# A change to a kernel

A Trainium2 kernel in raw Bass for eight cores. Each change is traced through the code before it is run; then its result is given, and at the end why.

## The inputs

From the reference program:

~~~python
kernel_name = 'mk_seq_postln_d1_jaxref_1024_7bf56a'
~~~

The reference program's inputs, by name, type and shape, before any split over the cores:

~~~text
L0_attn_h: float32 [8, 4096, 1024]
L0_attn_W_dkv: float32 [1024, 128]
L0_attn_b_dkv: float32 [128]
L0_attn_W_dq: float32 [1024, 128]
L0_attn_b_dq: float32 [128]
L0_attn_W_uk: float32 [128, 768]
L0_attn_b_uk: float32 [768]
L0_attn_W_uv: float32 [128, 1024]
L0_attn_b_uv: float32 [1024]
L0_attn_W_uq: float32 [128, 768]
L0_attn_b_uq: float32 [768]
L0_attn_W_qr: float32 [128, 256]
L0_attn_b_qr: float32 [256]
L0_attn_W_kr: float32 [1024, 256]
L0_attn_b_kr: float32 [256]
L0_attn_W_o: float32 [1024, 1024]
L0_attn_b_o: float32 [1024]
L0_ffn_kernel: float32 [1024, 1024]
L0_ffn_bias: float32 [1024]
L0_ffn_a: float32 [1024, 16]
L0_ffn_b: float32 [16, 1024]
~~~

## The kernel

This version passes the check below. Parts that the changes do not touch are left out, as marked.

~~~python
import numpy as np
import ml_dtypes
import concourse.bass as bass
import concourse.mybir as mybir
from concourse.bass_utils import run_bass_kernel_spmd
from contextlib import ExitStack
F32 = mybir.dt.float32
BF16 = mybir.dt.bfloat16
AF = mybir.ActivationFunctionType
ALU = mybir.AluOpType
AX = mybir.AxisListType
bfdt = ml_dtypes.bfloat16
D = 1024
H = 16
NP = H // 2
RANK = 16
MAGIC = 12582912.0
def _host_layout(inp, S):
# ... lines 19 to 54 left out
    cosT = np.zeros((128, S), f32)
    sinT = np.zeros((128, S), f32)
# ... lines 57 to 61 left out
    def rows(W):
        n = W.shape[1]
        return W.reshape(8, 128, n).transpose(1, 0, 2).reshape(128, 8 * n)
    small = np.concatenate(
        [np.asarray(inp["L0_attn_b_dkv"], f32).reshape(128, 1),
# ... lines 67 to 72 stand in the diff
        ident=np.eye(128, dtype=f32).astype(bfdt),
        b_uv=np.asarray(inp["L0_attn_b_uv"], f32).reshape(1, 1024),
        b_o=np.asarray(inp["L0_attn_b_o"], f32).reshape(1, 1024),
        b_ffn=np.asarray(inp["L0_ffn_bias"], f32).reshape(1, 1024),
        Wdkv_l=rows(np.asarray(inp["L0_attn_W_dkv"], f32)),
        Wdq_l=rows(np.asarray(inp["L0_attn_W_dq"], f32)),
# ... lines 79 to 85 stand in the diff
    "ld_ht0", "ld_ht1", "ld_ht2", "ld_ht3", "ld_tabk0", "ld_tabk1", "ld_h0", "ld_tabq", "st_cq0", "st_cq1",
    "st_rk0", "st_rk1",
    "ld_krot0", "ld_krot1", "ld_cq", "st_rqa", "st_rqc",
    "ld_qr0", "ld_qr1", "ld_qr2", "ld_qr3", "ld_qr4", "ld_qr5", "ld_qr6", "ld_qr7",
    "ld_rec", "st_wo", "st_wf", "ld_wj0", "ld_wj1", "st_max", "ld_max",
    "ld_wo0", "ld_wo1", "ld_wo2", "ld_wo3", "ld_wf0", "ld_wf1", "ld_wf2", "ld_wf3", "ld_wfk",
    "ld_x0", "ld_x1", "st_x0", "st_x1", "st_out0", "st_out1",
# ... lines 93 to 102 stand in the diff
    NKC = S // 128
    NSP = S // 512
    NPAIR = NQT * NP
    NG = NPAIR * NKC
    TU = NP * NKC
    LAST = NQT - 1
    nc = bass.Bass("TRN2", target_bir_lowering=False)
    dr = {}
    def din(name, shape, dt=F32):
        dr[name] = nc.dram_tensor(name, list(shape), dt, kind="ExternalInput").ap()
    din("h", (S, D))
    din("hG", (NSP, 128, 4096))
    din("Wdkv_l", (128, 1024))
    din("Wdq_l", (128, 1024))
    din("Wq_cat", (128, 1024))
    din("Wk_cat", (128, 1024))
    din("Wqr_jm", (128, 256))
    din("Wkr_l", (128, 2048))
# ... lines 121 to 127 stand in the diff
    din("ident", (128, 128), BF16)
    din("small", (128, 6 + 2 * NP))
    din("b_uv", (1, 1024))
    din("b_o", (1, 1024))
    din("b_ffn", (1, 1024))
    out_d = nc.dram_tensor("out", [S, D], F32, kind="ExternalOutput").ap()
    def scratch(name, shape, dt):
        return nc.dram_tensor(name, list(shape), dt, kind="Internal").ap()
# ... lines 136 to 142 left out
    sbt = nc.alloc_sbuf_tensor
    Ksb = sbt("Ksb", [128, NP * S], BF16)
    Vsb = sbt("Vsb", [128, NKC * 1024], BF16)
    Qsb = sbt("Qsb", [128, NP * 512], BF16)
    Psb = sbt("Psb", [128, 4096], BF16)
    osb = sbt("osb", [128, 2 * NP * 512], BF16)
    wbuf = sbt("wbuf", [128, 8192], BF16)
    X = sbt("X", [128, 2048], F32)
# ... lines 151 to 157 stand in the diff
    ident_sb = sbt("ident_sb", [128, 128], BF16)
    ones_sb = sbt("ones_sb", [128, 32], BF16)
    cq_sb = sbt("cq_sb", [128, 512], BF16)
    cos_sb = sbt("cos_sb", [128, 512], BF16)
    sin_sb = sbt("sin_sb", [128, 512], BF16)
    qra = sbt("qra", [128, 512], BF16)
    qrs = sbt("qrs", [128, 512], BF16)
# ... lines 165 to 171 stand in the diff
    bqr_sb, bkr_sb = small_sb[:, 2 + 2 * NP:4 + 2 * NP], small_sb[:, 4 + 2 * NP:6 + 2 * NP]
    eps_sb = sbt("eps_sb", [128, 1], F32)
    bns = sbt("bns", [128, 12], F32)
    mv = sbt("mv", [128, 2], F32)
    vare = sbt("vare", [128, 1], F32)
    half_sb = sbt("half_sb", [128, 1], F32)
    rstd = sbt("rstd", [128, 1], F32)
    gmax = sbt("gmax", [128, 9], F32)
    scl = sbt("scl", [128, 3], F32)
    wjs = sbt("wjs", [128, 4 * 32], F32)
    assert nc.sbuf_bytes_remaining >= 0
    PS = nc.alloc_psum_tensor("PS", [128, 4096], F32)
    PSb = PS.ap().bitcast(BF16)
    def bank(b):
        return PS[:, 512 * b:512 * (b + 1)]
    def Xh(n, half):
        return X[:, 1024 * (n % 2) + 512 * half:1024 * (n % 2) + 512 * (half + 1)]
    def Xt(n):
        return X[:, 1024 * (n % 2):1024 * (n % 2 + 1)]
# ... lines 191 to 193 left out
    def osb_tok(qt, sub, c):
        o = 4096 * (qt % 2) + 512 * c + 128 * sub
        return osb[:, o:o + 128]
# ... lines 197 to 205 left out
    cqst = (x1b[:, 0:512], x1b[:, 512:1024])
# ... lines 207 to 209 left out
    kra = (Vsb[:, v_last:v_last + 512], rbcb[:, 0:512])
    krc = (Vsb[:, v_last + 512:v_last + 1024], rec.ap().bitcast(BF16))
# ... lines 212 to 215 left out
    def cq_stores(s):
        return s // 2 if s % 2 == 0 else s // 2 + 1
    KsbF = Ksb.ap().bitcast(F32)
# ... lines 219 to 225 stand in the diff
             for k in ((0, 2) if NSP > 4 else (0, 2, 4))][:10]
    q0_steps = [("qr", 0, 0), ("qr", 0, 1)] + [("qp", 0, p) for p in range(NP)]
    events = []
    def at(tile, t, st):
        events.append((tile * 256 + t, len(events), st))
    when_q7 = 4
    for T in range(NQT):
# ... lines 233 to 244 stand in the diff
            for k in range(2):
                seq.append((106, ("qr", nx, k)))
            seq.append((112, ("qp", nx, 0)))
            seq.append((112, ("qp", nx, 1)))
        if tail:
            seq.append((114, ("tr", qt, 3)))
        if more:
# ... lines 252 to 271 stand in the diff
            for k in range(5):
                at(T, e + 1 + 2 * k, ("rope", nx, k))
            at(T, e + 13, ("rs", nx))
            for p in range(7):
                at(T, max(when["qp", nx, p] + 1, e + 20), ("qs", nx, p))
# ... lines 277 to 291 stand in the diff
        t = 16 + 7 * j if j < 8 else 96 + 10 * (j - 8)
        at(0, t, ("wj", j))
        at(0, (16 + 7 * (j - 2) if j < 10 else 96 + 10 * (j - 10)) + 2 if j >= 2 else 0.5, ("wl", j))
    at(0, 82, ("ws", 0))
    for c in range(4):
        at(0, 12 + 14 * c, ("wo", -1, c))
        at(0, 24 + 14 * c, ("wos", c))
    events.sort()
    bg_at = {}
    misc_no = {}
    n_misc = 0
    for k in range(2):
        misc_no["qr", 0, k] = n_misc
        n_misc += 1
    for p in range(NP):
        misc_no["qp", 0, p] = n_misc
        n_misc += 1
    for tm, _, st in events:
        g = int(tm) // 256 * TU + int((tm % 256) * TU / 256)
# ... lines 311 to 321 stand in the diff
    ep_at = {}
    for P in range(NPAIR):
        for k, off in enumerate((1, 2, 3, 4, 5, 5, 5 + max(1, NKC // 4 - 1))):
            ep_at.setdefault(min((P + 1) * NKC + off, NG), []).append((P, k))
    with ExitStack() as ctx:
        sem = {n: ctx.enter_context(nc.semaphore(n)) for n in SEMS}
# ... lines 328 to 332 left out
        st_cq = (sem["st_cq0"], sem["st_cq1"])
        ld_qr = [sem["ld_qr%d" % p] for p in range(8)]
        ld_wj = (sem["ld_wj0"], sem["ld_wj1"])
        ld_wo = [sem["ld_wo%d" % c] for c in range(4)]
        ld_wf = [sem["ld_wf%d" % c] for c in range(4)]
# ... lines 338 to 342 left out
        def _(sp):
            sp.dma_start(out=small_sb[:, :], in_=dr["small"]).then_inc(sem["ld_small"], 16)
            sp.dma_start(out=ident_sb[:, :], in_=dr["ident"]).then_inc(sem["ld_small"], 16)
# ... lines 346 to 350 left out
            def q_step(st):
                qt, par = st[1], st[1] % 2
                tau = 512 * qt
                if st[0] == "ql":
                    if qt:
                        sp.wait_ge(st_cq[par], 16 * cq_stores(qt))
                        sp.wait_ge(sem["mm_misc"], misc_no["qp", qt - 1, 7] + 1)
# ... lines 358 to 364 left out
                if st[0] == "rs":
                    sp.wait_ge(sem["ev_misc"], misc_no["qr", qt, 1] + 1)
# ... lines 367 to 371 left out
                if st[0] == "qs":
# ... lines 373 to 375 left out
                    sp.wait_ge(sem["ev_misc"], misc_no["qp", qt, p] + 1)
# ... lines 377 to 396 left out
            for s in range(NSP):
# ... lines 398 to 406 left out
                if s:
                    sp.wait_ge(sem["ev_cq"], s + 1)
                    sp.dma_start(out=cq_scr[:, tau:tau + 512], in_=cqst[s % 2]
                                 ).then_inc(st_cq[s % 2], 16)
# ... lines 411 to 423 left out
            def ep_step(P, k):
                if k == 5:
                    sp.wait_ge(sem["rec_done"], 4 * (P + 1))
                    if P:
                        sp.wait_ge(sem["nrm_done"], P)
# ... lines 429 to 435 left out
                                ).then_inc(sem["ld_rec"], 16)
            def tail_step(st):
                if st[0] == "xl":
# ... lines 439 to 445 stand in the diff
                    else:
                        sp.wait_ge(st_out[n % 2], 16 * (2 * ((n - 2) // 8) + (n - 2) % 4 // 2 + 1))
                    if ph == 1:
                        src = dr["h"][512 * qt + 128 * sub:512 * qt + 128 * (sub + 1), :]
# ... lines 450 to 452 left out
                    sp.dma_start(out=Xt(n), in_=src).then_inc(ld_x[n % 2], 16)
                if st[0] == "ap":
                    qt, ph, sub = st[1:]
                    n = ln_no(qt, ph, sub)
                    sp.wait_ge(sem["ln_dve"], 4 * n + 4)
                    if ph == 1:
                        sp.dma_start(out=x1_scr[128 * sub:128 * (sub + 1), :], in_=Xt(n)
                                     ).then_inc(st_x[n % 2], 16)
                    else:
                        sp.dma_start(out=out_d[512 * qt + 128 * sub:512 * qt + 128 * (sub + 1), :],
                                     in_=Xt(n)).then_inc(st_out[n % 2], 16)
                if st[0] == "wos":
                    c = st[1]
                    sp.wait_ge(ld_wo[c], 16)
                    sp.dma_start(out=wo_p[:, 2048 * c:2048 * (c + 1)],
                                 in_=wbuf[:, 2048 * c:2048 * (c + 1)]).then_inc(sem["st_wo"], 16)
# ... lines 469 to 475 stand in the diff
                        sp.wait_ge(sem["mm_kr"], 2 * NSP)
                        sp.wait_ge(sem["mm_cq"], NSP)
                    sp.dma_start(out=Xt(j), in_=dr["W_ffn"][128 * (j % 8):128 * (j % 8 + 1), :]
                                 ).then_inc(ld_wj[j % 2], 16)
                if st[0] == "ws":
                    sp.wait_ge(sem["wscl"], 1)
                    sp.dma_start(out=max_scr[0:1, :], in_=gmax[:, 8:9]).then_inc(sem["st_max"], 16)
# ... lines 483 to 491 stand in the diff
                for P, k in ep_at.get(g, ()):
                    ep_step(P, k)
                for st in bg_at.get(g, ()):
# ... lines 495 to 498 left out
                if g == wfk_at:
                    sp.wait_ge(sem["s_done"], wfk_at)
                    for c in range(4):
                        sp.wait_ge(sem["st_wf"], 128)
                        sp.dma_start(out=wfk[:, 2048 * c:2048 * (c + 1)],
# ... lines 504 to 517 left out
            sp.wait_ge(st_out[0], 16 * 2 * LAST)
            sp.wait_ge(st_out[1], 16 * 2 * LAST)
            sp.wait_ge(sem["st_end"], 16 * 8)
        @block.gpsimd
        def _(gp):
            def load_h(s):
# ... lines 524 to 528 left out
                for k in range(2):
                    gp.dma_start(
                        out=hTb[b][:, 2048 * k:2048 * (k + 1)],
                        in_=dr["hG"][s][:, 2048 * k:2048 * (k + 1)]
                    ).then_inc(sem["ld_h0"] if s == 0 and k == 0 else ld_ht[b], 16)
            gp.dma_start(out=wdkv_sb, in_=dr["Wdkv_l"]).then_inc(sem["ld_wdkv"], 16)
            load_h(0)
            gp.dma_start(out=wkr_sb, in_=dr["Wkr_l"]).then_inc(sem["ld_wkr"], 16)
            gp.dma_start(out=wdq_sb, in_=dr["Wdq_l"]).then_inc(sem["ld_wdq"], 16)
            load_h(1)
            gp.dma_start(out=wk_sb, in_=dr["Wk_cat"]).then_inc(sem["ld_wk"], 16)
            gp.dma_start(out=wuv_sb, in_=dr["W_uv"]).then_inc(sem["ld_wuv"], 16)
            gp.dma_start(out=buv_sb, in_=dr["b_uv"].partition_broadcast(128)
                         ).then_inc(sem["ld_buv"], 16)
            gp.dma_start(out=wq_sb[:, :], in_=dr["Wq_cat"]).then_inc(sem["ld_wq"], 16)
# ... lines 544 to 554 stand in the diff
            gp.wait_ge(sem["rope_k"], 5 * NSP)
            gp.dma_start(out=bo_sb[:, :], in_=dr["b_o"].partition_broadcast(128)
                         ).then_inc(sem["ld_tail"], 16)
            gp.dma_start(out=bf_sb[:, :], in_=dr["b_ffn"].partition_broadcast(128)
                         ).then_inc(sem["ld_tail"], 16)
            def tail_step(st):
                if st[0] == "xl":
                    qt, ph, sub = st[1:]
                    n = ln_no(qt, ph, sub)
                    if n == 0:
                        gp.wait_ge(sem["ld_tail"], 64)
                    gp.wait_ge(ld_x[n % 2], 16 * (n // 2 + 1))
                    gp.tensor_tensor(Xt(n), Xt(n), (bo_sb if ph == 1 else bf_sb)[:, :], op=ALU.add
                                     ).then_inc(sem["bias_in"], 1)
# ... lines 569 to 575 stand in the diff
                    gp.wait_ge(sem["ln_rstd"], 2 * n + 1)
                    gp.tensor_tensor(rstd[:, :], vare[:, :], half_sb[:, :], op=ALU.pow
                                     ).then_inc(sem["ln_rstd"], 1)
                if st[0] == "ap" and st[2] == 1:
                    qt, ph, sub = st[1:]
                    n = ln_no(qt, ph, sub)
                    gp.wait_ge(sem["ln_dve"], 4 * n + 4)
                    if n == 0:
                        gp.wait_ge(sem["st_wf"], 128)
                    elif sub:
                        gp.wait_ge(sem["mm_misc"], misc_no["tr", qt, sub - 1] + 1)
                    else:
                        gp.wait_ge(sem["mm_misc"], misc_no["tr", qt - 1, 3] + 1)
                    gp.tensor_copy(x1b[:, :], Xt(n)).then_inc(sem["x1b_done"], 1)
                if st[0] == "wo":
                    qt, c = st[1:]
                    if qt < 0:
                        gp.wait_ge(sem["mm_cq"], NSP)
                        gp.dma_start(
                            out=wbuf[:, 2048 * c:2048 * (c + 1)].rearrange("p (j k) -> p j k", k=1024),
# ... lines 596 to 616 stand in the diff
                gp.tensor_tensor(XE[i], XE[i], bo_sb[:, :], op=ALU.add).then_inc(sem["bias_e"], 1)
            for i in range(4):
                gp.wait_ge(sem["x1_e"], i + 1)
                gp.tensor_tensor(XE[i], XE[i], bf_sb[:, :], op=ALU.add).then_inc(sem["bias_e"], 1)
        @block.tensor
        def _(pe):
            def q_step(st):
                qt = st[1]
                n = misc_no[st]
                out = bank(7) if qt else bank(1)
                if st[0] == "qr":
# ... lines 628 to 633 left out
                    if n:
                        pe.wait_ge(sem["ev_misc"], n)
                    pe.matmul(out, wqr_sb[:, 128 * blk:128 * (blk + 1)], cq_sb[:, :]
                              ).then_inc(sem["mm_misc"], 1)
                if st[0] == "qp":
                    p = st[2]
                    pe.wait_ge(sem["ev_misc"], n)
                    pe.matmul(out, wq_sb[:, 128 * p:128 * (p + 1)], cq_sb[:, :]
                              ).then_inc(sem["mm_misc"], 1)
# ... lines 643 to 656 left out
            def kr_cq_mm(s, n):
# ... lines 658 to 669 left out
                else:
                    if n == 16 and s == 0:
                        pe.wait_ge(sem["ld_wdq"], 16)
                    if n == 16 and s:
                        pe.wait_ge(sem["ev_cq"], s)
                        done = sum(1 for a, _ in q0_at if a <= s)
                        pe.wait_ge(sem["ev_misc"], done)
# ... lines 677 to 680 left out
            def kv_mm(s, k):
# ... lines 682 to 694 left out
                pe.matmul(bank(6 + half), ckv[:, 128 * i:128 * (i + 1)],
                          wuv_sb[:, 512 * half:512 * (half + 1)]).then_inc(sem["mm_v"], 1)
            for s in range(NSP + 1):
                if s < NSP:
                    ckv_mm(s)
                for k in range(8):
# ... lines 701 to 705 left out
                    if s < NSP:
                        for n in range(3 * k, 3 * k + 3):
                            kr_cq_mm(s, n)
# ... lines 709 to 726 stand in the diff
                    pe.wait_ge(sem["ev_misc"], misc_no[st])
                    pe.wait_ge(sem["x1b_done"], 4 * qt + sub + 1)
                    for c in range(8):
# ... lines 730 to 757 stand in the diff
                if g == 0:
                    pe.wait_ge(sem["ev_ckv"], NSP)
                    pe.wait_ge(sem["ev_cq"], NSP)
                    pe.wait_ge(sem["ev_kr"], 2 * NSP)
                    pe.wait_ge(sem["ev_misc"], 10)
# ... lines 763 to 769 left out
                for hh in range(2):
                    rows = slice(64 * hh, 64 * (hh + 1))
# ... lines 772 to 776 left out
            def values(g):
                P, p = g // NKC, (g // NKC) % NP
                b0 = 2048 + 512 * (P % 2)
                first, last = g % NKC == 0, g % NKC == NKC - 2
                if g == 0:
                    pe.wait_ge(sem["ev_kn"], 8 * NSP)
                    pe.wait_ge(sem["ev_v"], 8 * NSP)
                if first and P >= 2:
                    pe.wait_ge(sem["nrm_done"], P - 1)
                for u in (g, g + 1):
                    pe.wait_ge(sem["exp_done"], u + 1)
                    p0 = 1024 * (u % 4)
                    for j in range(4):
                        v0 = 1024 * (u % NKC) + 128 * p + 32 * j
                        pe.matmul(PS[32 * j:32 * (j + 1), b0:b0 + 512], Vsb[:, v0:v0 + 32],
# ... lines 792 to 798 stand in the diff
                    for j in range(4):
                        p0 = 1024 * (u % 4) + 256 * j
                        m = pe.matmul(PS[32 * j:32 * (j + 1), 3072:3328], ones_sb[:, :],
                                      Psb[:, p0:p0 + 256], start=first and u == g,
                                      stop=last and u > g)
                m.then_inc(sem["pv_done"], 2)
            for g in range(NG):
# ... lines 806 to 808 left out
                for st in bg_at.get(g, ()):
                    if st[0] in ("qr", "qp"):
# ... lines 811 to 814 left out
            pe.wait_ge(sem["exp_done"], NG)
            pe.wait_ge(sem["ev_misc"], n_misc)
            for i in range(4):
                for half in range(2):
                    for c in range(8):
                        if i == 0 and half == 0:
                            pe.wait_ge(sem["nrm_done"], NP * LAST + c + 1)
                            if c % 2 == 0:
                                pe.wait_ge(ld_wo[c // 2], 16 * (LAST + 1))
                        m = pe.matmul(bank(2 * i + half), osb_tok(LAST, i, c),
                                      wbuf[:, 1024 * c + 512 * half:1024 * c + 512 * (half + 1)],
                                      start=(c == 0), stop=(c == 7))
                    m.then_inc(sem["mm_oe"], 1)
            def turn(i):
                pe.wait_ge(sem["x1b_e"], i + 1)
                pe.wait_ge(sem["add_e"], 2 * i + 2)
                for c in range(8):
# ... lines 832 to 862 stand in the diff
        def _(act):
            def kr_evac(s, blk):
# ... lines 865 to 867 left out
                act.activation((krc if blk else kra)[s % 2], bank(2 + blk), AF.Identity,
                               bias=bkr_sb[:, blk:blk + 1]).then_inc(sem["ev_kr"], 1)
            for s in range(NSP + 1):
                if s == 0:
                    act.wait_ge(sem["ld_small"], 32)
                if s < NSP:
# ... lines 874 to 876 left out
                    act.activation(ckv_sb[s % 2], bank(0), AF.Identity, bias=bdkv_sb[:, 0:1]
                                   ).then_inc(sem["ev_ckv"], 1)
                for k in range(8):
                    if s:
                        t0 = S * k + 512 * (s - 1)
                        act.wait_ge(sem["mm_kn"], 8 * (s - 1) + k + 1)
                        act.activation(Ksb[:, t0:t0 + 512], bank(4 + k % 2), AF.Identity,
                                       bias=bkc_sb[:, k:k + 1]).then_inc(sem["ev_kn"], 1)
                    if s < NSP and k == 2:
                        kr_evac(s, 0)
                    if s < NSP and k == 5:
                        kr_evac(s, 1)
                if s < NSP:
                    act.wait_ge(sem["mm_cq"], s + 1)
                    if s >= 3:
                        act.wait_ge(st_cq[s % 2], 16 * cq_stores(s - 2))
                    act.activation(cqst[s % 2] if s else cq_sb[:, :], bank(1), AF.Identity,
                                   bias=bdq_sb[:, 0:1]).then_inc(sem["ev_cq"], 1)
            for g in range(NG):
                act.wait_ge(sem["s_done"], g + 1)
# ... lines 897 to 903 stand in the diff
                               PS[:, 1024 * (g % 2):1024 * (g % 2 + 1)],
                               AF.Exp, scale=0.125).then_inc(sem["exp_done"], 1)
            cell = [wjs[:, 32 * i:32 * (i + 1)] for i in range(4)]
            def inv_std(i, ph):
                c0 = 16 * ph
                n = 4 * ph + i
                act.wait_ge(sem["mv_e"], n + 1)
# ... lines 911 to 915 left out
            for i in range(5):
                if i < 4:
                    inv_std(i, 0)
                    act.wait_ge(sem["nb_e"], i + 1)
                    act.activation(x1be[i], XE[i], AF.Identity, bias=cell[i][:, 14:15],
                                   scale=cell[i][:, 15:16]).then_inc(sem["x1b_e"], 1)
                if i >= 1:
                    act.wait_ge(sem["tr_e"], i)
                    act.activation(osb_sub(LAST, i - 1),
                                   PSb[:, 2048 * (i - 1):2048 * (i - 1) + 1024].rearrange(
                                       "p (c t) -> p c t", t=128), AF.Copy
                                   ).then_inc(sem["x1t_e"], 1)
            for i in range(4):
                inv_std(i, 1)
                act.wait_ge(sem["nb_e"], 4 + i + 1)
# ... lines 931 to 936 left out
        def _(dve):
# ... lines 938 to 940 left out
            def rot_mult(a, sw, cos, sin, name, n0):
                dve.wait_ge(sem[name], n0 + 2)
                dve.tensor_tensor(a, a, cos, op=ALU.mult).then_inc(sem[name], 1)
                dve.tensor_tensor(sw, sw, sin, op=ALU.mult).then_inc(sem[name], 1)
            def rot_add(a, sw, name, n0):
                dve.wait_ge(sem[name], n0 + 4)
                dve.tensor_tensor(a, a, sw, op=ALU.add).then_inc(sem[name], 1)
            def q_step(st):
                qt = st[1]
                if st[0] == "qr":
                    blk = st[2]
                    dve.wait_ge(sem["mm_misc"], misc_no[st] + 1)
# ... lines 953 to 956 left out
                    dve.tensor_scalar((qrc if blk else qra)[:, :], bank(7 if qt else 1), bqr_sb[:, blk:blk + 1],
                                      None, op0=ALU.add).then_inc(sem["ev_misc"], 1)
                if st[0] == "rope":
                    k = st[2]
                    if k == 0:
                        dve.wait_ge(sem["ld_tabq"], 32 * (qt + 1))
                        dve.wait_ge(sem["ev_misc"], misc_no["qr", qt, 0] + 1)
# ... lines 964 to 977 left out
                if st[0] == "qp":
                    p = st[2]
                    dve.wait_ge(sem["mm_misc"], misc_no[st] + 1)
                    if qt:
                        dve.wait_ge(sem["s_done"], ((qt - 1) * NP + p + 1) * NKC)
                    dve.tensor_scalar(Qsb[:, 512 * p:512 * (p + 1)], bank(7 if qt else 1), bqc_sb[:, p:p + 1],
                                      None, op0=ALU.add).then_inc(sem["ev_misc"], 1)
            def v_evac(s, k):
# ... lines 986 to 988 left out
                if s == NSP - 1 and k == 0:
                    dve.wait_ge(st_rk[0], 32 * (NSP // 2))
# ... lines 991 to 1015 left out
            def ep_step(P, k):
                qt, p = P // NP, P % NP
                if k == 0:
                    dve.wait_ge(sem["pv_done"], (P + 1) * NKC)
                    if P:
                        dve.wait_ge(sem["ld_rec"], 128 * P)
                    dve.tensor_copy(rec[:, :], PS[:, 3072:3328]).then_inc(sem["den_free"], 1)
                if 1 <= k <= 4:
                    if k == 1:
                        dve.wait_ge(sem["den_free"], P + 1)
                    cols = slice(64 * (k - 1), 64 * k)
                    dve.reciprocal(rec[:, cols], rec[:, cols]).then_inc(sem["rec_done"], 1)
# ... lines 1028 to 1034 stand in the diff
                dve.wait_ge(sem["ln_dve"], 4 * n + half)
                dve.bn_stats(bns[:, 6 * half:6 * (half + 1)], Xh(n, half)).then_inc(sem["ln_dve"], 1)
                if half:
# ... lines 1038 to 1044 stand in the diff
                    dve.wait_ge(sem["mm_misc"], m + 1)
                    dve.wait_ge(sem["bias_in"], n + 1)
                    dve.tensor_tensor(Xh(n, half), bank(7), Xh(n, half), op=ALU.add
                                      ).then_inc(sem["ev_misc"], 1)
                    dve.wait_ge(sem["ev_misc"], m + 1)
                    stats(n, half)
                if st[0] == "ap":
                    n = ln_no(*st[1:])
                    dve.wait_ge(sem["ln_rstd"], 2 * n + 2)
                    dve.tensor_scalar(Xt(n), Xt(n), mv[:, 0:1], rstd[:, 0:1], op0=ALU.subtract,
                                      op1=ALU.mult).then_inc(sem["ln_dve"], 1)
                if st[0] == "tr":
                    qt, sub = st[1:]
                    dve.wait_ge(sem["mm_misc"], misc_no[st] + 1)
# ... lines 1059 to 1070 stand in the diff
                    if j < 8:
                        dve.tensor_reduce(gmax[:, j:j + 1], Xt(j), axis=AX.X, op=ALU.max,
                                          apply_absolute_value=True).then_inc(sem["wj_free"], 1)
                    if j == 7:
                        dve.wait_ge(sem["wj_free"], 8)
                        dve.tensor_reduce(gmax[:, 8:9], gmax[:, 0:8], axis=AX.X, op=ALU.max
                                          ).then_inc(sem["wscl"], 1)
                    if j >= 8:
                        dve.wait_ge(sem["wscl"], 4)
# ... lines 1080 to 1092 stand in the diff
                                      ).then_inc(sem["wscl"], 1)
                    dve.wait_ge(sem["wscl"], 2)
                    dve.tensor_scalar(scl[:, 1:2], scl[:, 0:1], float(np.float32(1.0 / 7.0)), None,
                                      op0=ALU.mult).then_inc(sem["wscl"], 1)
                    dve.wait_ge(sem["wscl"], 3)
                    dve.reciprocal(scl[:, 2:3], scl[:, 1:2]).then_inc(sem["wscl"], 1)
            for g in range(NG + 1):
                for P, k in ep_at.get(g, ()):
                    ep_step(P, k)
                for st in bg_at.get(g, ()):
                    if st[0] in ("qr", "qp", "rope"):
# ... lines 1104 to 1107 left out
            def add_stats(i, ph):
                c0 = 16 * ph
                for half in range(2):
                    n = 8 * ph + 2 * i + half
                    hs = slice(512 * half, 512 * (half + 1))
                    dve.wait_ge(sem["mm_fe" if ph else "mm_oe"], 2 * i + half + 1)
                    dve.wait_ge(sem["bias_e"], 4 * ph + i + 1)
                    dve.tensor_tensor(XE[i][:, hs], bank(2 * i + half), XE[i][:, hs], op=ALU.add
                                      ).then_inc(sem["add_e"], 1)
                    dve.wait_ge(sem["add_e"], add_no[ph, i, half] + 1)
                    dve.bn_stats(cell[i][:, c0 + 6 * half:c0 + 6 * (half + 1)], XE[i][:, hs]
                                 ).then_inc(sem["bn_e"], 1)
                dve.wait_ge(sem["bn_e"], 2 * (4 * ph + i) + 2)
                dve.bn_aggr(cell[i][:, c0 + 12:c0 + 14], cell[i][:, c0:c0 + 12]
                            ).then_inc(sem["mv_e"], 1)
            add_no = {}
            def neg_mean(i, ph):
                c0 = 16 * ph
                n = 4 * ph + i
                dve.wait_ge(sem["lnr_e"], 2 * n + 2)
                dve.wait_ge(sem["mv_e"], n + 1)
                dve.tensor_scalar(cell[i][:, c0 + 14:c0 + 15], cell[i][:, c0 + 12:c0 + 13],
                                  cell[i][:, c0 + 15:c0 + 16], -1.0, op0=ALU.mult, op1=ALU.mult
                                  ).then_inc(sem["nb_e"], 1)
            def norm1(i):
# ... lines 1133 to 1148 stand in the diff
                    for half in range(2):
                        add_no[st[2], st[1], half] = n_add
                        n_add += 1
            for st in order:
                if st[0] == "a":
                    add_stats(st[1], st[2])
                if st[0] == "b":
# ... lines 1156 to 1163 stand in the diff
    B, S, _ = h_all.shape
    const = _host_layout(inputs, S)
    nc = build_program(S)
    shared = {k: np.ascontiguousarray(v) for k, v in const.items()}
    in_maps = []
    for c in range(B):
# ... lines 1170 to 1173 left out
        in_maps.append(m)
    res = run_bass_kernel_spmd(nc, in_maps, core_ids=list(range(B)))
    out = np.stack([np.asarray(r["out"]) for r in res.results], axis=0)
    return out.astype(np.float32)
~~~

## The check

Each version is built for the chip and then run in the instruction-level simulator with its race detector on. The run must end, and the outputs must be finite and agree with the reference within bounds. A version can fail by a data race, a semaphore race, a deadlock, NaN or inf, wrong values, a read of memory that it has not written, or a refusal by the build. The simulator fills memory that was never written with NaN and refuses most reads of bytes that still belong to an earlier tile.

## Change 1, to the kernel above

~~~diff
--- before.py
+++ after.py
@@ -67,6 +67,8 @@
          np.asarray(inp["L0_attn_b_dq"], f32).reshape(128, 1), bq_cat, bk_cat, bqr_jm, bkr_jm], axis=1)
     bpad = np.zeros((128, 1024), f32)
     bpad[0:16] = np.asarray(inp["L0_ffn_b"], f32)
+    apad = np.zeros((128, 1024), f32)
+    apad[0:16] = np.asarray(inp["L0_ffn_a"], f32).T
     return dict(
         Wq_cat=Wq_cat, Wk_cat=Wk_cat, Wqr_jm=Wqr_jm, Wkr_l=rows(Wkr_jm), small=small,
         cosT=cosT.astype(bfdt), sinT=sinT.astype(bfdt), bpad=bpad,
@@ -79,7 +81,7 @@
         W_uv=np.asarray(inp["L0_attn_W_uv"], f32),
         W_o=np.asarray(inp["L0_attn_W_o"], f32),
         W_ffn=np.asarray(inp["L0_ffn_kernel"], f32),
-        a_l=rows(np.asarray(inp["L0_ffn_a"], f32)),
+        a_t=apad,
     )
 SEMS = (
     "ld_small", "ld_buv", "ld_wdkv", "ld_wdq", "ld_wkr", "ld_wk", "ld_wuv", "ld_wq", "ld_tail",
@@ -93,10 +95,10 @@
     "ld_xe0", "ld_xe1", "ld_xe2", "ld_xe3", "st_end",
     "init", "bias_in", "x1b_done", "bias_e",
     "mm_ckv", "mm_cq", "mm_kr", "mm_kn", "mm_v", "s_done", "pv_done", "mm_misc",
-    "mm_oe", "tr_e", "mm_ze", "mm_fe",
+    "mm_oe", "tr_e", "mm_fe",
     "ev_ckv", "ev_cq", "ev_kr", "ev_kn", "exp_done", "ln_rstd", "x1b_e", "x1t_e", "fin_e", "lnr_e",
     "rope_k", "ev_v", "rope_q", "ev_misc", "den_free", "rec_done", "nrm_done", "ln_dve",
-    "wj_free", "wq1", "wqz", "wscl", "add_e", "bn_e", "mv_e", "x1_e", "z_e", "nb_e",
+    "wj_free", "wq1", "wq2", "wscl", "add_e", "bn_e", "mv_e", "x1_e", "nb_e",
 )
 def build_program(S):
     NQT = S // 512
@@ -121,7 +123,7 @@
     din("W_uv", (128, 1024))
     din("W_o", (D, D))
     din("W_ffn", (D, D))
-    din("a_l", (128, 8 * RANK))
+    din("a_t", (128, 1024))
     din("bpad", (128, 1024))
     din("cosT", (128, S), BF16)
     din("sinT", (128, S), BF16)
@@ -151,7 +153,7 @@
     x1b = sbt("x1b", [128, 1024], BF16)
     wq_sb = sbt("wq_sb", [128, 1024], BF16)
     wqr_sb = sbt("wqr_sb", [128, 256], BF16)
-    a_sb = sbt("a_sb", [128, 128], BF16)
+    a_sb = sbt("a_sb", [128, 1024], BF16)
     bpad_sb = sbt("bpad_sb", [128, 1024], BF16)
     bo_sb = sbt("bo_sb", [128, 1024], BF16)
     bf_sb = sbt("bf_sb", [128, 1024], BF16)
@@ -165,7 +167,6 @@
     qrc = sbt("qrc", [128, 512], BF16)
     rec = sbt("rec", [128, 256], F32)
     rbc = sbt("rbc", [128, 512], F32)
-    zb_sb = sbt("zb_sb", [128, 128], BF16)
     small_sb = sbt("small_sb", [128, 6 + 2 * NP], F32)
     bdkv_sb, bdq_sb = small_sb[:, 0:1], small_sb[:, 1:2]
     bqc_sb, bkc_sb = small_sb[:, 2:2 + NP], small_sb[:, 2 + NP:2 + 2 * NP]
@@ -219,7 +220,6 @@
     wfk = Ksb[:, 0:8192]
     XE = [KsbF[:, 4096 + 1024 * i:4096 + 1024 * (i + 1)] for i in range(4)]
     x1be = [Vsb[:, 1024 * i:1024 * (i + 1)] for i in range(4)]
-    zbe = [Vsb[:, 4096 + 128 * i:4096 + 128 * (i + 1)] for i in range(4)]
     wfk_at = LAST * TU + NKC * 8192 // S
     xe_at = LAST * TU + NKC * 16384 // S
     q0_at = [(s, k) for s in range(2 if NSP > 4 else 1, NSP + 1)
@@ -233,12 +233,16 @@
         qt, nx = T - 1, T + 1
         tail, more = T > 0, nx < NQT
         seq = []
+        if T == 0:
+            for c in range(8):
+                for half in range(2):
+                    seq.append((100 + 10 * c + 4 * half, ("ab", 0, c, half)))
         if tail:
             seq.append((when_q7, ("qp", T, 7)))
             for sub in range(4):
                 for half in range(2):
-                    for i in range(4):
-                        seq.append((8, ("o", qt, sub, half, i)))
+                    for c in range(8):
+                        seq.append((8, ("o", qt, sub, half, c)))
                     if sub and half == 0:
                         seq.append((0, ("tr", qt, sub - 1)))
         if more:
@@ -252,20 +256,26 @@
             seq.append((112, ("qp", nx, 2)))
         if tail:
             for sub in range(4):
-                seq.append((122, ("z", qt, sub)))
                 for half in range(2):
-                    for i in range(5):
-                        seq.append((122, ("f", qt, sub, half, i)))
+                    for c in range(8):
+                        seq.append((122, ("f", qt, sub, half, c)))
         if more:
             for p in range(3, 7):
                 seq.append((32 * p + 34, ("qp", nx, p)))
         when = {}
-        t = 0.0
+        if T == 0:
+            seq.sort(key=lambda e: e[0])
+        t, last = 0.0, -2
         for lo, st in seq:
             t = max(t, lo)
-            when[st] = 2 * int(t / 2 + 0.5)
-            at(T, when[st], st)
-            t += 2.8
+            if st[0] in ("o", "f"):
+                slot = max(last if st[-1] else last + 2, 2 * int(t / 2 + 0.5))
+                t += 1.4 if st[0] == "o" else 1.6
+            else:
+                slot = max(last + 2, 2 * int(t / 2 + 0.5))
+                t = slot + 2
+            when[st] = last = slot
+            at(T, slot, st)
         if more:
             at(T, 70.0, ("ql", nx))
             e = when["qr", nx, 1]
@@ -277,15 +287,15 @@
             at(nx, when_q7 + 1, ("qs", nx, 7))
         if tail:
             ap_t = []
-            for ph, kind, i in ((1, "o", 3), (2, "f", 4)):
+            for ph, kind, i in ((1, "o", 7), (2, "f", 7)):
                 for sub in range(4):
                     e = when[kind, qt, sub, 1, i]
                     at(T, e + 2, ("la", qt, ph, sub))
                     at(T, e + 4, ("ap", qt, ph, sub))
                     ap_t.append(e + 4)
             for i in range(4):
-                at(T, when["o", qt, 3, 1, i] + 0.1, ("wf", qt, i))
-                at(T, when["f", qt, 3, 1, i] + 0.1, ("wo", qt, i))
+                at(T, when["o", qt, 3, 1, 2 * i + 1] + 0.1, ("wf", qt, i))
+                at(T, when["f", qt, 3, 1, 2 * i + 1] + 0.1, ("wo", qt, i))
             for n in range(8):
                 at(T, ap_t[n - 2] + 4 if n >= 2 else 1.0 + n, ("xl", qt, 1 + n // 4, n % 4))
     for j in range(16):
@@ -311,11 +321,11 @@
         bg_at.setdefault(min(g, NG - 1), []).append(st)
     for g in sorted(bg_at):
         for st in bg_at[g]:
-            if st[0] in ("qr", "qp", "tr", "z") or (st[0], st[-1]) in (("o", 3), ("f", 4)):
+            if st[0] in ("qr", "qp", "tr", "ab") or st[0] in ("o", "f") and st[-1] == 7:
                 misc_no[st] = n_misc
                 n_misc += 1
     def misc_of(st):
-        last = {"o": 3, "f": 4}
+        last = {"o": 7, "f": 7}
         return misc_no[st[:4] + (last[st[0]],)] if st[0] in last else misc_no[st]
     def ln_no(qt, ph, sub):
         return 8 * qt + 4 * (ph - 1) + sub
@@ -439,7 +449,7 @@
                     qt, ph, sub = st[1:]
                     n = ln_no(qt, ph, sub)
                     if n < 2:
-                        sp.wait_ge(sem["wqz"], 8)
+                        sp.wait_ge(sem["ev_misc"], misc_no["ab", 0, 7, 1] + 1)
                     elif (n - 2) % 8 < 4:
                         sp.wait_ge(st_x[n % 2], 16 * (2 * ((n - 2) // 8) + (n - 2) % 4 // 2 + 1))
                         sp.wait_ge(sem["x1b_done"], 4 * ((n - 2) // 8) + (n - 2) % 4 + 1)
@@ -469,7 +479,7 @@
                 if st[0] == "wl":
                     j = st[1]
                     if j >= 10:
-                        sp.wait_ge(sem["wqz"], j - 9)
+                        sp.wait_ge(sem["ev_misc"], misc_no["ab", 0, j - 10, 1] + 1)
                     elif j >= 2:
                         sp.wait_ge(sem["wj_free"], j - 1)
                     else:
@@ -483,9 +493,9 @@
                     sp.wait_ge(sem["st_max"], 16)
                     sp.dma_start(out=wjs[:, :], in_=max_scr[0:1, :].partition_broadcast(128)
                                  ).then_inc(sem["ld_max"], 16)
-                if st[0] == "wj" and st[1] >= 8:
-                    c = st[1] - 8
-                    sp.wait_ge(sem["wqz"], c + 1)
+                if st[0] == "ab" and st[3]:
+                    c = st[2]
+                    sp.wait_ge(sem["ev_misc"], misc_no["ab", 0, c, 1] + 1)
                     sp.dma_start(out=wf_p[:, 1024 * c:1024 * (c + 1)], in_=x1b[:, :]
                                  ).then_inc(sem["st_wf"], 16)
             for g in range(NG + 1):
@@ -544,11 +554,10 @@
             gp.dma_start(out=wqr_sb[:, :], in_=dr["Wqr_jm"]).then_inc(sem["ld_wq"], 16)
             gp.memset(half_sb[:, :], -0.5).then_inc(sem["init"], 1)
             gp.memset(eps_sb[:, :], 1e-5).then_inc(sem["init"], 1)
-            gp.memset(zb_sb[:, :], 0.0).then_inc(sem["init"], 1)
             gp.memset(ones_sb[:, :], 1.0).then_inc(sem["init"], 1)
             for s in range(2, NSP):
                 load_h(s)
-            gp.dma_start(out=a_sb[:, :], in_=dr["a_l"]).then_inc(sem["ld_tail"], 16)
+            gp.dma_start(out=a_sb[:, :], in_=dr["a_t"]).then_inc(sem["ld_tail"], 16)
             gp.dma_start(out=bpad_sb[:, :], in_=dr["bpad"]).then_inc(sem["ld_tail"], 16)
             for par in range(2):
                 gp.wait_ge(ld_krot[par], 16 * NSP)
@@ -569,7 +578,7 @@
                 if st[0] == "la":
                     n = ln_no(*st[1:])
                     if n == 0:
-                        gp.wait_ge(sem["init"], 4)
+                        gp.wait_ge(sem["init"], 3)
                     gp.wait_ge(sem["ln_dve"], 4 * n + 3)
                     gp.tensor_tensor(vare[:, :], mv[:, 1:2], eps_sb[:, 0:1], op=ALU.add
                                      ).then_inc(sem["ln_rstd"], 1)
@@ -596,21 +605,19 @@
                             in_=dr["W_o"][256 * c:256 * (c + 1), :].rearrange("(j p) k -> p j k", p=128)
                         ).then_inc(ld_wo[c], 16)
                     else:
-                        gp.wait_ge(sem["mm_misc"], misc_no["f", qt, 3, 1, 4] + 1)
+                        gp.wait_ge(sem["mm_misc"], misc_no["f", qt, 3, 1, 7] + 1)
                         gp.dma_start(out=wbuf[:, 2048 * c:2048 * (c + 1)],
                                      in_=wo_p[:, 2048 * c:2048 * (c + 1)]).then_inc(ld_wo[c], 16)
                 if st[0] == "wf":
                     qt, c = st[1:]
                     gp.wait_ge(sem["st_wf"], 128)
                     gp.wait_ge(sem["st_wo"], 64)
-                    gp.wait_ge(sem["mm_misc"], misc_no["o", qt, 3, 1, 3] + 1)
+                    gp.wait_ge(sem["mm_misc"], misc_no["o", qt, 3, 1, 7] + 1)
                     gp.dma_start(out=wbuf[:, 2048 * c:2048 * (c + 1)],
                                  in_=wf_p[:, 2048 * c:2048 * (c + 1)]).then_inc(ld_wf[c], 16)
             for g in range(NG):
                 for st in bg_at.get(g, ()):
                     tail_step(st)
-            gp.wait_ge(sem["pv_done"], NG)
-            gp.memset(Vsb[:, 4096:4608], 0.0).then_inc(sem["init"], 1)
             for i in range(4):
                 gp.wait_ge(ld_xe[i], 16)
                 gp.wait_ge(sem["ld_tail"], 64)
@@ -709,18 +716,17 @@
             def tail_step(st):
                 qt = st[1]
                 if st[0] == "o":
-                    sub, half, c2 = st[2:]
-                    if c2 == 0:
+                    sub, half, c = st[2:]
+                    if c == 0:
                         pe.wait_ge(sem["ev_misc"], misc_of(st))
-                    for c in (2 * c2, 2 * c2 + 1):
-                        if sub == 0 and half == 0:
-                            pe.wait_ge(sem["nrm_done"], NP * qt + c + 1)
-                            if c % 2 == 0:
-                                pe.wait_ge(ld_wo[c2], 16 * (qt + 1))
-                        m = pe.matmul(bank(7), osb_tok(qt, sub, c),
-                                      wbuf[:, 1024 * c + 512 * half:1024 * c + 512 * (half + 1)],
-                                      start=(c == 0), stop=(c == 7))
-                    if c2 == 3:
+                    if sub == 0 and half == 0:
+                        pe.wait_ge(sem["nrm_done"], NP * qt + c + 1)
+                        if c % 2 == 0:
+                            pe.wait_ge(ld_wo[c // 2], 16 * (qt + 1))
+                    m = pe.matmul(bank(7), osb_tok(qt, sub, c),
+                                  wbuf[:, 1024 * c + 512 * half:1024 * c + 512 * (half + 1)],
+                                  start=(c == 0), stop=(c == 7))
+                    if c == 7:
                         m.then_inc(sem["mm_misc"], 1)
                 if st[0] == "tr":
                     sub = st[2]
@@ -730,28 +736,24 @@
                         t = pe.transpose(PSb[:, 7168 + 128 * c:7168 + 128 * (c + 1)],
                                          x1b[:, 128 * c:128 * (c + 1)], ident_sb[:, :])
                     t.then_inc(sem["mm_misc"], 1)
-                if st[0] == "z":
-                    sub = st[2]
+                if st[0] == "ab":
+                    c, half = st[2:]
                     pe.wait_ge(sem["ev_misc"], misc_no[st])
-                    if qt == 0 and sub == 0:
+                    if c == 0 and half == 0:
                         pe.wait_ge(sem["ld_tail"], 64)
-                    for c in range(8):
-                        m = pe.matmul(PS[0:16, 3584:3712], a_sb[:, 16 * c:16 * (c + 1)],
-                                      osb_tok(qt, sub, c), start=(c == 0), stop=(c == 7))
-                    m.then_inc(sem["mm_misc"], 1)
+                    pe.matmul(bank(7), a_sb[:, 128 * c:128 * (c + 1)],
+                              bpad_sb[:, 512 * half:512 * (half + 1)]).then_inc(sem["mm_misc"], 1)
                 if st[0] == "f":
-                    sub, half, c2 = st[2:]
-                    if c2 == 0:
+                    sub, half, c = st[2:]
+                    if c == 0:
                         pe.wait_ge(sem["ev_misc"], misc_of(st))
-                    if sub == 0 and half == 0 and c2 < 4:
-                        pe.wait_ge(ld_wf[c2], 16 * (qt + 1))
-                    for c in range(2 * c2, min(8, 2 * c2 + 2)):
-                        pe.matmul(bank(7), osb_tok(qt, sub, c),
+                    if sub == 0 and half == 0 and c % 2 == 0:
+                        pe.wait_ge(ld_wf[c // 2], 16 * (qt + 1))
+                    m = pe.matmul(bank(7), osb_tok(qt, sub, c),
                                   wbuf[:, 1024 * c + 512 * half:1024 * c + 512 * (half + 1)],
-                                  start=(c == 0), stop=False)
-                    if c2 == 4:
-                        pe.matmul(bank(7), zb_sb[:, :], bpad_sb[:, 512 * half:512 * (half + 1)],
-                                  start=False, stop=True).then_inc(sem["mm_misc"], 1)
+                                  start=(c == 0), stop=(c == 7))
+                    if c == 7:
+                        m.then_inc(sem["mm_misc"], 1)
             def scores(g):
                 qt, p, kc = g // TU, (g // NKC) % NP, g % NKC
                 b0 = 1024 * (g % 2)
@@ -792,7 +794,7 @@
                                   Psb[:, p0 + 512 * (j // 2):p0 + 512 * (j // 2 + 1)],
                                   start=first and u == g, stop=last and u > g)
                 if g == 0:
-                    pe.wait_ge(sem["init"], 4)
+                    pe.wait_ge(sem["init"], 3)
                 if first and P:
                     pe.wait_ge(sem["den_free"], P)
                 for u in (g, g + 1):
@@ -832,31 +834,19 @@
                     t = pe.transpose(PSb[:, 2048 * i + 128 * c:2048 * i + 128 * (c + 1)],
                                      x1be[i][:, 128 * c:128 * (c + 1)], ident_sb[:, :])
                 t.then_inc(sem["tr_e"], 1)
-            def lora(i):
-                b0 = 1024 * i + 512
-                pe.wait_ge(sem["x1t_e"], i + 1)
-                for c in range(8):
-                    m = pe.matmul(PS[0:16, b0:b0 + 128], a_sb[:, 16 * c:16 * (c + 1)],
-                                  osb_tok(LAST, i, c), start=(c == 0), stop=(c == 7))
-                m.then_inc(sem["mm_ze"], 1)
             def ffn(i):
                 if i == 0:
                     pe.wait_ge(sem["ld_wfk"], 64)
+                pe.wait_ge(sem["x1t_e"], i + 1)
                 for half in range(2):
-                    if half:
-                        pe.wait_ge(sem["z_e"], i + 1)
                     for c in range(8):
-                        pe.matmul(bank(2 * i + half), osb_tok(LAST, i, c),
-                                  wfk[:, 1024 * c + 512 * half:1024 * c + 512 * (half + 1)],
-                                  start=(c == 0), stop=False)
-                    if half == 0:
-                        pe.wait_ge(sem["z_e"], i + 1)
-                    pe.matmul(bank(2 * i + half), zbe[i], bpad_sb[:, 512 * half:512 * (half + 1)],
-                              start=False, stop=True).then_inc(sem["mm_fe"], 1)
+                        m = pe.matmul(bank(2 * i + half), osb_tok(LAST, i, c),
+                                      wfk[:, 1024 * c + 512 * half:1024 * c + 512 * (half + 1)],
+                                      start=(c == 0), stop=(c == 7))
+                    m.then_inc(sem["mm_fe"], 1)
             for i in range(5):
                 if i < 4:
                     turn(i)
-                    lora(i)
                 if i >= 1:
                     ffn(i - 1)
         @block.scalar
@@ -897,7 +887,7 @@
                 if g >= 4:
                     act.wait_ge(sem["pv_done"], g - 3)
                 if g == 0:
-                    act.wait_ge(sem["init"], 4)
+                    act.wait_ge(sem["init"], 3)
                 if g == 2:
                     act.wait_ge(sem["ev_v"], 8 * NSP)
                 act.activation(Psb[:, 1024 * (g % 4):1024 * (g % 4 + 1)],
@@ -1028,7 +1018,7 @@
                 if k == 6:
                     dve.wait_ge(sem["ld_rec"], 128 * (P + 1))
                     if qt >= 2 and p == 0:
-                        dve.wait_ge(sem["mm_misc"], misc_no["f", qt - 2, 3, 1, 4] + 1)
+                        dve.wait_ge(sem["mm_misc"], misc_no["f", qt - 2, 3, 1, 7] + 1)
                     dve.tensor_tensor(osb_pair(qt, p), bank(4 + P % 2), rbc[:, :], op=ALU.mult
                                       ).then_inc(sem["nrm_done"], 1)
             def stats(n, half):
@@ -1038,7 +1028,7 @@
                     dve.wait_ge(sem["ln_dve"], 4 * n + 2)
                     dve.bn_aggr(mv[:, :], bns[:, :]).then_inc(sem["ln_dve"], 1)
             def tail_step(st):
-                if (st[0], st[-1]) in (("o", 3), ("f", 4)):
+                if (st[0], st[-1]) in (("o", 7), ("f", 8)):
                     qt, sub, half = st[1:4]
                     n = ln_no(qt, 1 if st[0] == "o" else 2, sub)
                     m = misc_of(st)
@@ -1059,12 +1049,18 @@
                     dve.tensor_copy(osb_sub(qt, sub),
                                     PSb[:, 7168:8192].rearrange("p (c t) -> p c t", t=128)
                                     ).then_inc(sem["ev_misc"], 1)
-                if st[0] == "z":
-                    qt, sub = st[1:]
+                if st[0] == "ab":
+                    c, half = st[2:]
+                    hs = slice(512 * half, 512 * (half + 1))
                     dve.wait_ge(sem["mm_misc"], misc_no[st] + 1)
-                    if qt == 0 and sub == 0:
-                        dve.wait_ge(sem["init"], 4)
-                    dve.tensor_copy(zb_sb[0:16, :], PS[0:16, 3584:3712]).then_inc(sem["ev_misc"], 1)
+                    dve.wait_ge(sem["wq2"], c + 1)
+                    if c:
+                        dve.wait_ge(sem["st_wf"], 16 * c)
+                    elif half == 0:
+                        dve.wait_ge(st_cq[0], 16 * cq_stores(NSP - 2))
+                        dve.wait_ge(st_cq[1], 16 * cq_stores(NSP - 1))
+                    dve.tensor_tensor(x1b[:, hs], bank(7), Xt(c)[:, hs], op=ALU.add
+                                      ).then_inc(sem["ev_misc"], 1)
                 if st[0] == "wj":
                     j = st[1]
                     dve.wait_ge(ld_wj[j % 2], 16 * (j // 2 + 1))
@@ -1080,13 +1076,8 @@
                         dve.tensor_scalar(Xt(j), Xt(j), scl[:, 2:3], MAGIC, op0=ALU.mult,
                                           op1=ALU.add).then_inc(sem["wq1"], 1)
                         dve.wait_ge(sem["wq1"], j - 7)
-                        if j == 8:
-                            dve.wait_ge(st_cq[0], 16 * cq_stores(NSP - 2))
-                            dve.wait_ge(st_cq[1], 16 * cq_stores(NSP - 1))
-                        else:
-                            dve.wait_ge(sem["st_wf"], 16 * (j - 8))
-                        dve.tensor_scalar(x1b[:, :], Xt(j), MAGIC, scl[:, 1:2], op0=ALU.subtract,
-                                          op1=ALU.mult).then_inc(sem["wqz"], 1)
+                        dve.tensor_scalar(Xt(j), Xt(j), MAGIC, scl[:, 1:2], op0=ALU.subtract,
+                                          op1=ALU.mult).then_inc(sem["wq2"], 1)
                 if st[0] == "ws":
                     dve.wait_ge(sem["ld_max"], 16)
                     dve.tensor_reduce(scl[:, 0:1], wjs[:, :], axis=AX.X, op=ALU.max
@@ -1133,16 +1124,10 @@
                 dve.wait_ge(sem["x1b_e"], i + 1)
                 dve.tensor_scalar(XE[i], XE[i], cell[i][:, 12:13], cell[i][:, 15:16],
                                   op0=ALU.subtract, op1=ALU.mult).then_inc(sem["x1_e"], 1)
-            def z_copy(i):
-                dve.wait_ge(sem["mm_ze"], i + 1)
-                if i == 0:
-                    dve.wait_ge(sem["init"], 5)
-                dve.tensor_copy(zbe[i][0:16, :], PS[0:16, 1024 * i + 512:1024 * i + 640]
-                                ).then_inc(sem["z_e"], 1)
-            order = [("a", 0, 0), ("b", 0, 0), ("a", 1, 0), ("n", 0), ("b", 1, 0), ("z", 0),
+            order = [("a", 0, 0), ("b", 0, 0), ("a", 1, 0), ("n", 0), ("b", 1, 0),
                      ("a", 2, 0), ("n", 1), ("b", 2, 0), ("a", 3, 0), ("n", 2), ("b", 3, 0),
-                     ("z", 1), ("a", 0, 1), ("n", 3), ("b", 0, 1), ("z", 2), ("a", 1, 1), ("b", 1, 1),
-                     ("z", 3), ("a", 2, 1), ("b", 2, 1), ("a", 3, 1), ("b", 3, 1)]
+                     ("a", 0, 1), ("n", 3), ("b", 0, 1), ("a", 1, 1), ("b", 1, 1),
+                     ("a", 2, 1), ("b", 2, 1), ("a", 3, 1), ("b", 3, 1)]
             n_add = 0
             for st in order:
                 if st[0] == "a":
@@ -1156,8 +1141,6 @@
                     neg_mean(st[1], st[2])
                 if st[0] == "n":
                     norm1(st[1])
-                if st[0] == "z":
-                    z_copy(st[1])
     return nc
 def kernel(**inputs):
     h_all = np.asarray(inputs["L0_attn_h"], np.float32)
~~~

### Trace

1. Diff, in order.
- Host: `apad` (128, 1024) holds `L0_ffn_a` transposed in rows 0:16; `a_l` becomes `a_t`.
- SEMS: `mm_ze`, `z_e`, `wqz` go; `wq2` comes.
- SBUF: `a_sb` grows to [128, 1024] BF16; `zb_sb` and `zbe` go.
- Schedule: `("ab", 0, c, half)` is added at T == 0; `o` runs c 0..7, `f` runs c 0..7, `z` goes; slots are spaced anew. `la`, `ap`, `wf`, `wo` times key on the new indices.
- `misc_no` is given to `ab` and to `o`/`f` with last index 7; `misc_of` likewise.
- SP: `xl`, `wl` and the `wf_p` store wait on `ev_misc` of `ab`.
- Pool: the zero memsets go, `init` counts 3, and the waits on `mm_misc` use index 7.
- PE: `o` and `f` do one matmul a step; `ab` writes bank 7; the tail loses `lora`.
- ACT: `init` 3.
- DVE: the osb wait uses index 7; the evacuation test becomes `(("o", 7), ("f", 8))`; `ab` adds bank 7 to `Xt(c)` into `x1b`; `wj` writes `Xt(j)` in place; `z_copy` goes.

2. Host and operands. `L0_ffn_a` was cut by `rows` into 8 x 128 rows of 16, so it is 1024 x 16 and its transpose fits `apad[0:16]`. For `ab`, the stationary `a_sb[:, 128c:128(c+1)]` and the moving `bpad_sb[:, 512 half:...]` both have 128 rows, with rows 16:128 zero on both sides. The output is [128, 512] F32, one bank: a(128 rows of W_ffn) times b. That matches the rows in `Xt(c)`, loaded from `W_ffn[128*(j%8):...]` with j = c + 8. The DMA that fills `a_sb` casts F32 to BF16 on `gp`, where the Trainium skill's DMA page allows a cast. `ld_tail` still counts a, bpad, bo, bf = 64. Legal and written.

3. Space. `a_sb` adds 1792 bytes a partition and `zb_sb` gives back 256, so the growth is 1536 bytes. The total is not formed here.

4. `init`. The memsets that remain are `half_sb`, `eps_sb`, `ones_sb`: 3. Waits in `la`, `values` and ACT all ask 3, and no wait for 4 or 5 is left in the printed code. The count agrees.

5. `ab` schedule. How large is S? `XE[3]` ends at `KsbF` column 8192, that is `Ksb` column 16384, and `Ksb` has 8*S columns, so S >= 2048 and NQT >= 4. Sorted, the T = 0 slots run: ab(0,0) 100, ab(0,1) 104, qr 106, qr 108, ab(1,0) 110, qp 112, 114, 116, ab(1,1) 118, ab(2,0) 120, ab(2,1) 124. `wj` for j = 8, 9, 10, 11 sits at 96, 106, 116, 126, ahead of its own ab. `wl` 10 (time 98) on SP waits for ab(0,1) at 104; DVE needs nothing new from SP up to there, since `wj` 9 was loaded at 88. `wl` 11 (108) waits for ab(1,1) at 118. With S = 2048 that is g = 54 against g = 59; the DVE step k = 6 at g = 56 needs `ld_rec`, which SP issues in its k = 5 step at g = 53, before. At `wl` 14 (138, g = 69) the SP loop runs `ep_step` before the background steps, so k = 5 of P = 3 precedes the wait. No cycle here.

6. `ab` data. DVE's in-place `Xt(j)` is ordered by `wq1 >= j - 7` and the read by `wq2 >= c + 1`. `x1b` is reused after `st_wf >= 16 * c`, which covers all c earlier stores; the first use waits on both `st_cq`. The store waits for `misc_no["ab", 0, c, 1] + 1`, so both halves are in. `wl` j waits for ab(j - 10, 1), the last reader of that `Xt` slot; `xl` n < 2 waits for ab(7, 1). Bank 7 is serialised by `pe.wait_ge(sem["ev_misc"], misc_no[st])`. These close.

7. `o` steps at T = 1, qt = 0. PE sub 0 half 0: c = 0 waits `misc_of(st)`, c = 7 increments `mm_misc`. DVE matches `("o", 7)`, adds bank 7, and increments `ev_misc`. One against one, for each of the 8 groups; the three `tr` steps between them and the fourth at 114 also increment `ev_misc`. Balanced.

8. `f` steps at T = 1. The generator is `for c in range(8): seq.append((122, ("f", qt, sub, half, c)))`, so the last element is 0..7. The numbering takes `st[-1] == 7`. Does DVE ever match one? Its test is `(st[0], st[-1]) in (("o", 7), ("f", 8))`. For `("f", 0, 0, 0, 7)` the pair is `("f", 7)`, not in the tuple; `("f", 8)` is never generated. The later printed branches of the DVE `tail_step` are `ap`, `tr`, `ab`, `wj`, `ws`, and none takes `f`. The `f` evacuation is never emitted.

9. Consequence. Let m be `misc_no["f", 0, 0, 0, 7]`. PE at c = 0 waits `ev_misc >= m`, which the earlier steps satisfy. At c = 7 it makes `mm_misc` m + 1. The next numbered step is m + 1; if it is f(0, half 1), PE waits `ev_misc >= m + 1` at c = 0. A `qp` placed next asks the same, `pe.wait_ge(sem["ev_misc"], n)` with n = m + 1. Can another increment lift `ev_misc`? Every printed increment belongs to a numbered step whose DVE code first waits `mm_misc >= misc_no + 1`, at least m + 2 here, and PE cannot supply that. `ev_misc` therefore stays at m and PE stops for ever.

10. The rest of the cycle. PE stops, so `s_done` and `pv_done` stop, and ACT and DVE starve. The statistics for n = 4 are missing too: Pool's `la` waits `ln_dve >= 4 * n + 3` = 19, while 17 to 19 were to come from `stats`. DVE's `ap` for that n waits `ln_rstd >= 10` in turn. Even without the PE block those two would hang.

11. Tail after the loop. `ffn(i)` waits `x1t_e >= i + 1`, then writes both banks 2i and 2i + 1; `x1t_e` follows ACT's copy out of the transpose in bank 2i, and bank 2i + 1 was evacuated before `turn` passed `add_e >= 2 * i + 2`. The `order` list keeps each `a` and `b` once per sub-tile and phase, and each `n` once per sub-tile. Sound, but never reached.

12. Weighing. The merged low-rank weight path at T = 0 traces clean for order and reuse. The mismatch `("f", 8)` against a step index that ends at 7 is certain on every schedule and is met in tile 1, with NQT >= 4. No earlier fault was found in the printed lines. The forecast is a hang: PE waits on `ev_misc` for an evacuation that no engine performs.

Verdict before the run: it deadlocks (chance of passing: 2 in 100).

### Result

The version deadlocked.

~~~text
DeadlockException: Deadlock detected!
simulate(): machine quiescent with 5 timeline(s) still parked — deadlock:
  Core 0: DVE waits for PL, PL waits for DVE.
  Core 0: DVE is stuck at I-36417 (EventSemaphore, just before kernel.py:1044): ln_rstd (Sem181) is 8 and must be >= 10. PL I-1671 (TensorTensor, kernel.py:583) would add 1, but comes 1 instruction after I-1670, where PL is stuck; 103 more instructions would add to it.
  Core 0: PL is stuck at I-1670 (EventSemaphore, just before kernel.py:583): ln_dve (Sem193) is 16 and must be >= 19. DVE I-36418 (TensorScalarPtr, kernel.py:1044) would add 1, but comes 1 instruction after I-36417, where DVE is stuck; 123 more instructions would add to it.
  Core 0: ACT is stuck at I-30767 (EventSemaphore, just before kernel.py:893): s_done (Sem170) is 393 and must be >= 394. PE I-7772 (Matmult, kernel.py:775) would add 1, but comes 5 instructions after I-7767, where PE is stuck; 1654 more instructions would add to it.
  Core 0: SP is stuck at I-476 (EventSemaphore, just before kernel.py:472): ln_dve (Sem193) is 16 and must be >= 20. DVE I-36418 (TensorScalarPtr, kernel.py:1044) would add 1, but comes 1 instruction after I-36417, where DVE is stuck; 123 more instructions would add to it.
  Core 0: PE is stuck at I-7767 (EventSemaphore, just before kernel.py:752): ev_misc (Sem189) is 53 and must be >= 54. DVE I-36445 (TensorScalarPtr, kernel.py:973) would add 1, but comes 28 instructions after I-36417, where DVE is stuck; 126 more instructions would add to it.
~~~

## Trying a fix

Steps 8 to 10 of the trace found this fault. PE's park at ev_misc 53, needing 54, is step 9's missing evacuation increment; ln_dve 16 against 19 and ln_rstd 8 against 10 are step 10's n = 4. The repair has to let DVE's `tail_step` match `("f", 7)`, the index that numbering, PE and Pool already use.

~~~diff
--- before.py
+++ after.py
@@ -1029,5 +1029,5 @@
                     dve.bn_aggr(mv[:, :], bns[:, :]).then_inc(sem["ln_dve"], 1)
             def tail_step(st):
-                if (st[0], st[-1]) in (("o", 7), ("f", 8)):
+                if (st[0], st[-1]) in (("o", 7), ("f", 7)):
                     qt, sub, half = st[1:4]
                     n = ln_no(qt, 1 if st[0] == "o" else 2, sub)
~~~

Each of the eight `f` groups of a tile then gets one `mm_misc` and one `ev_misc`, and `stats` supplies `ln_dve` 17 to 19 for n = 4, so PE, Pool and DVE move on. No semaphore or byte is added. What remains open is whatever the hang hid: later tiles, the tail after the loop, and the numeric bounds with the low-rank product merged into BF16 weights. Those parts traced clean, so a pass is likely. Chance of passing: 92 in 100.

The patched version passed the check.

The pass confirms that the `f` evacuation was the only fault the check meets, and that later tiles, the tail and numeric bounds hold in the simulator; the patched version was not run on a chip. It cures the fault and gives up nothing. The forecast's "Those parts traced clean" is false for the numeric bounds, which no step of the trace examined, and for the later tiles, since the trace follows the schedule only through tile 1.

## Why change 1 failed

The rule comes from the code: a wait needs enough increments issued before it, and an engine issues them only for the steps that its dispatch test names. Before the change the last `f` index was 4, and the numbering and DVE's guard, `("f", 4)`, both named it.

The count bears this out: 10 + 25 + 18 = 53 numbered steps come before the first `f` group, so PE issues that group and stops at the second. A chip would hang too, since the increments are absent from the program.

The trace in hindsight. The trace's forecast was right, by the real cause. Step 8 decided it, and steps 9 and 10 gave the waits that the message confirms.
One false number, in step 5: "`wj` 9 was loaded at 88". `("wl", 9)` is placed at 16 + 7 * 7 + 2 = 67, which leaves the step's conclusion standing. Step 7's 114 is the time asked for the fourth `tr`; two `qp` steps asked for at 112 come before it, so its slot is no earlier than 116, and the step's balance is unchanged.
The build, with its assert on `nc.sbuf_bytes_remaining`, had already settled in the failing version the space sum that step 3 left open; the pass of the patched version also settles, for the simulator, the order in steps 5, 6 and 11; step 11's tail was not reached in the failing run.

To carry over. When a change renumbers the substeps of a scheduled step, compare the final index in the generator, in the numbering and in every engine's dispatch test, since one wrong tuple silently drops that engine's work and its increments.
